# A change to a kernel

A Trainium2 kernel in Tile. Each change is traced through the code before it is run; then its result is given, and at the end why.

## The inputs

From the reference program:

~~~python
kernel_name = 'mk_adj_resnorm_d2_adj_512_70ba11'
def setup_inputs(seed: int = 0):
    np.random.seed(seed)
    _w = jnp.asarray
    def _rec_inputs():
        import jax
        import jax.numpy as jnp
        _gk = jax.random.key(seed)
        x = -0.0005207 + 1.001 * jax.random.normal(jax.random.fold_in(_gk, 1), (64, 256, 512), jnp.float32)
        _a = jax.random.bernoulli(jax.random.fold_in(_gk, 2), 0.0625, (64, 256, 256))
        _a = jnp.logical_or(_a, jnp.eye(256, dtype=bool))
        _af = _a.astype(jnp.float32)
        adj = _af
        _nm = jnp.ones((64, 256), dtype=bool)
        nodemask = _nm
        return x, adj, nodemask
    x, adj, nodemask = _rec_inputs()
    def _L0_gnn_setup():
        import jax, jax.numpy as jnp
        import numpy as np
        N = 4096
        F_IN = 512
        UNITS = 64
        HEADS = 8
        NEG_BIG = -10000000000.0
        key = jax.random.key(seed)
        ks = jax.random.split(key, 7)
        X = jax.random.normal(ks[0], (1, N, F_IN), dtype=jnp.float32)
        A = (jax.random.uniform(ks[1], (1, N, N)) < 0.008).astype(jnp.float32)
        A = jnp.maximum(A, jnp.eye(N, dtype=jnp.float32)[None])
        glorot = lambda k, shp: jax.random.uniform(k, shp, jnp.float32, -1.0, 1.0) * jnp.sqrt(6.0 / (shp[-2] + shp[-1]))
        W = glorot(ks[2], (HEADS, F_IN, UNITS))
        b = jnp.zeros((HEADS, UNITS), dtype=jnp.float32)
        a_self = glorot(ks[3], (HEADS, UNITS, 1))[..., 0]
        a_neigh = glorot(ks[4], (HEADS, UNITS, 1))[..., 0]
        return {'X': X, 'A': A, 'W': W, 'b': b, 'a_self': a_self, 'a_neigh': a_neigh}
    _L0_gnn_all = _L0_gnn_setup()
    _L0_gnn_in = {k: v for k, v in _L0_gnn_all.items() if k in ('W', 'b', 'a_self', 'a_neigh', )}
    del _L0_gnn_all
    def _L1_gnn_setup():
        import jax, jax.numpy as jnp
        import numpy as np
        HEADS = 8
        DIM_HEAD = 64
        LA = 0.33
        LD = 0.33
        LG = 0.33
        key = jax.random.key(seed)
        ks = jax.random.split(key, 6)
        B, N, D = (4, 1024, 512)
        inner = HEADS * DIM_HEAD
        x = jax.random.normal(ks[0], (B, N, D), jnp.float32)
        mask = jax.random.uniform(ks[1], (B, N)) < 0.9
        adjacency_mat = (jax.random.uniform(ks[2], (B, N, N)) < 0.05).astype(jnp.float32)
        distance_mat = jax.random.uniform(ks[3], (B, N, N), jnp.float32) * 5.0
        W_qkv = jax.random.normal(ks[4], (D, inner * 3), jnp.float32) * 0.02
        W_out = jax.random.normal(ks[5], (inner, D), jnp.float32) * 0.02
        b_out = jnp.zeros((D,), jnp.float32)
        return {'x': x, 'mask': mask, 'adjacency_mat': adjacency_mat, 'distance_mat': distance_mat, 'W_qkv': W_qkv, 'W_out': W_out, 'b_out': b_out}
    _L1_gnn_all = _L1_gnn_setup()
    _L1_gnn_in = {k: v for k, v in _L1_gnn_all.items() if k in ('W_qkv', 'W_out', 'b_out', )}
    del _L1_gnn_all
    return {
        "x": x,
        "adj": adj,
        "nodemask": nodemask,
        "L0_gnn_W": _L0_gnn_in["W"],
        "L0_gnn_b": _L0_gnn_in["b"],
        "L0_gnn_a_self": _L0_gnn_in["a_self"],
        "L0_gnn_a_neigh": _L0_gnn_in["a_neigh"],
        "L1_gnn_W_qkv": _L1_gnn_in["W_qkv"],
        "L1_gnn_W_out": _L1_gnn_in["W_out"],
        "L1_gnn_b_out": _L1_gnn_in["b_out"],
    }
~~~

## The kernel

This version passes the check below.

~~~python
from contextlib import ExitStack
import concourse.bass as bass
import concourse.tile as tile
from concourse import mybir
from concourse.masks import make_identity
from concourse._compat import with_exitstack
FT = mybir.dt.float32
U8 = mybir.dt.uint8
AF = mybir.ActivationFunctionType
ALU = mybir.AluOpType
AX = mybir.AxisListType
@with_exitstack
def kernel_body(
    ctx: ExitStack,
    tc: tile.TileContext,
    x: bass.AP,
    adj: bass.AP,
    nodemask: bass.AP,
    w0: bass.AP,
    b0: bass.AP,
    a_self: bass.AP,
    a_neigh: bass.AP,
    w_qkv: bass.AP,
    w_out: bass.AP,
    b_out: bass.AP,
    out: bass.AP,
):
    nc = tc.nc
    P = 128
    NB, N, F = x.shape
    H, _, U = w0.shape
    T = N // P
    C = F // P
    HG = H // 2
    UA = U + 1
    NEG = 1e10
    HIDE = 2.0**100
    TINY = 1e-30
    LA = 0.33
    L_BOTH = 0.33
    EPS = 1e-5
    consts = ctx.enter_context(tc.tile_pool(name="consts", bufs=1))
    io = ctx.enter_context(tc.tile_pool(name="io", bufs=3))
    work = ctx.enter_context(tc.tile_pool(name="work", bufs=2))
    small = ctx.enter_context(tc.tile_pool(name="small", bufs=4))
    dram = ctx.enter_context(
        tc.tile_pool(name="dram", bufs=3, space=bass.MemoryType.DRAM)
    )
    psum = ctx.enter_context(
        tc.tile_pool(name="psum", bufs=2, space=bass.MemoryType.PSUM)
    )
    def ps_tile(shape, name):
        return psum.tile(shape, FT, tag="mm", name=name, bufs=4)
    matmul = nc.tensor.matmul
    def transpose(dst, src):
        nc.tensor.transpose(dst, src, ident[: src.shape[0], : src.shape[0]])
    traced, last = set(), {}
    def in_order():
        new = []
        for ins in reversed(nc.cur_bb.bb.instructions):
            if ins.name in traced:
                break
            traced.add(ins.name)
            new.append(ins)
        for ins in reversed(new):
            if ins.engine in last:
                tc.add_manual_dep(
                    ins,
                    last[ins.engine],
                    mybir.DependencyInfo(
                        mybir.DependencyClass.NoSync, mybir.DependencyReason.DATA
                    ),
                    reason="order of the source",
                )
            last[ins.engine] = ins.name
    X, XB, ADJB, MROW = {}, {}, {}, {}
    B = 32
    Q = P // B
    def load_blocks(dst, src):
        for q in range(Q):
            nc.sync.dma_start(
                dst[q * B : (q + 1) * B],
                src.rearrange("(k r) (c q s) -> q r c k s", r=B, q=Q, s=B)[q],
            )
    def transpose_blocks(dst, src):
        nc.vector.transpose(
            dst.rearrange("p c n -> p (c n)"), src.rearrange("p c k s -> p (c k s)")
        )
    def load(b):
        if b > 0:
            XB[b] = io.tile([P, C, N // B, B], FT, tag="xb", name=f"xb_{b}", bufs=2)
            load_blocks(XB[b], x[b])
        ADJB[b] = io.tile([P, T, N // B, B], FT, tag="adj", name=f"adj_{b}", bufs=2)
        load_blocks(ADJB[b], adj[b])
        MROW[b] = io.tile([P, N], U8, tag="mask", name=f"mask_{b}", bufs=4)
        nc.sync.dma_start(MROW[b], nodemask[b].partition_broadcast(P))
    def load_rows(b):
        X[b] = io.tile([P, T, F], FT, tag="x", name=f"x_{b}", bufs=2)
        nc.sync.dma_start(X[b], x[b].rearrange("(t p) f -> p t f", p=P))
    load_rows(0)
    w0_sb = consts.tile([P, C, H, U], FT, name="w0_sb")
    a_bc = consts.tile([P, 2, F], FT, name="a_bc")
    mask_sb = io.tile([NB, N], U8, tag="mask", name="mask_sb", bufs=4)
    for c in range(C):
        nc.sync.dma_start(
            w0_sb[:, c], w0[:, c * P : (c + 1) * P, :].rearrange("h p u -> p h u")
        )
        if c == 0:
            nc.sync.dma_start(mask_sb, nodemask)
            for k, a in enumerate((a_self, a_neigh)):
                nc.sync.dma_start(
                    a_bc[:, k], a.rearrange("h u -> (h u)").partition_broadcast(P)
                )
    b0_bc = consts.tile([P, F], FT, name="b0_bc")
    nc.sync.dma_start(b0_bc, b0.rearrange("h u -> (h u)").partition_broadcast(P))
    load(0)
    if NB > 1:
        load(1)
    wqkv_sb = consts.tile([P, C, 3, H, U], FT, name="wqkv_sb")
    bo_bc = consts.tile([P, F], FT, name="bo_bc")
    wo_sb = consts.tile([P, C, F], FT, name="wo_sb")
    ident = consts.tile([P, P], FT, name="ident")
    make_identity(nc, ident)
    eps = consts.tile([P, 1], FT, name="eps")
    nc.vector.memset(eps, EPS)
    neg = consts.tile([P, 1], FT, name="neg")
    nc.vector.memset(neg, -NEG)
    ones = consts.tile([P, P // 4], FT, name="ones")
    nc.vector.memset(ones, 1.0 / LA)
    mhalf = consts.tile([P, T], FT, name="mhalf")
    nc.vector.memset(mhalf, -0.5)
    maskf = work.tile([NB, N], FT, tag="adjT", name="maskf", bufs=1)
    nc.vector.tensor_copy(maskf, mask_sb)
    pm = ps_tile([P, T, NB], "pm")
    for t in range(T):
        transpose(pm[:, t, :], maskf[:, t * P : (t + 1) * P])
    hide = consts.tile([P, T, NB], FT, name="hide")
    nc.vector.tensor_scalar(hide, pm, -1.0, HIDE, op0=ALU.add, op1=ALU.mult)
    m33 = consts.tile([P, T, NB], FT, name="m33")
    nc.vector.tensor_scalar_mul(m33, pm, L_BOTH)
    maskz = work.tile([NB, N], FT, tag="far", name="maskz", bufs=1)
    nc.vector.transpose(maskz, maskf)
    rowmask = consts.tile([P, NB // B, N // B, B], FT, name="rowmask")
    for g in range(NB // B):
        for k in range(Q):
            nc.sync.dma_start(
                rowmask[k * B : (k + 1) * B, g].rearrange("p i b -> p (i b)"),
                maskz[g * B : (g + 1) * B, :],
            )
    def load_weights1():
        for s in range(3):
            for c in range(C):
                nc.sync.dma_start(
                    wqkv_sb[:, c, s],
                    w_qkv[c * P : (c + 1) * P, :].rearrange(
                        "p (h s u) -> p s h u", s=3, u=U
                    )[:, s],
                )
        nc.sync.dma_start(bo_bc, b_out.partition_broadcast(P))
        nc.sync.dma_start(wo_sb, w_out.rearrange("(c p) f -> p c f", p=P))
        for c in range(C):
            nc.vector.tensor_scalar_mul(wqkv_sb[:, c, 0], wqkv_sb[:, c, 0], U**-0.5)
    def weighted(g, t, weights, v, b, what):
        av = ps_tile([P, HG, UA], f"av_{what}_{b}_{g}_{t}")
        for k in range(HG):
            h = g * HG + k
            for j in range(T):
                matmul(
                    av[:, k, :],
                    weights[h][:, j, t * P : (t + 1) * P],
                    v[:, j, h, :],
                    start=(j == 0),
                    stop=(j == T - 1),
                )
        return av
    def layernorm(dst, src, b, what):
        mv = small.tile([P, T, 2], FT, tag="mv", name=f"mv_{what}_{b}")
        for t in range(T):
            st = small.tile([P, 6], FT, tag="st", name=f"st_{what}_{b}_{t}")
            nc.vector.bn_stats(st, src[:, t, :])
            nc.vector.bn_aggr(mv[:, t, :], st)
        rstd = small.tile([P, T], FT, tag="rstd", name=f"rstd_{what}_{b}")
        nc.gpsimd.tensor_scalar_add(rstd, mv[:, :, 1], EPS)
        nc.gpsimd.tensor_tensor(rstd, rstd, mhalf, op=ALU.pow)
        def apply():
            shift = small.tile([P, T], FT, tag="shift", name=f"shift_{what}_{b}")
            nc.vector.scalar_tensor_tensor(
                shift, mv[:, :, 0], -1.0, rstd, op0=ALU.mult, op1=ALU.mult
            )
            for t in range(T):
                nc.scalar.activation(
                    dst[:, t, :],
                    src[:, t, :],
                    AF.Identity,
                    bias=shift[:, t : t + 1],
                    scale=rstd[:, t : t + 1],
                )
        return apply
    V0, GB, CCOL, AT, CT = {}, {}, {}, {}, {}
    def proj0(b):
        xT = work.tile([P, C, N], FT, tag="xT", name=f"xT_{b}")
        feat = work.tile([P, T, H, U], FT, tag="feat", name=f"feat_{b}", bufs=1)
        V0[b] = work.tile([P, T, H, UA], FT, tag="v0", name=f"v0_{b}", bufs=1)
        GB[b] = work.tile([P, H, N + 1], FT, tag="gb", name=f"gb_{b}", bufs=1)
        ecol = small.tile([P, T, 2, H], FT, tag="ecol", name=f"ecol_{b}", bufs=2)
        CCOL[b] = small.tile([P, T, H], FT, tag="ccol", name=f"ccol_{b}", bufs=2)
        wcol = small.tile([P, T, H], FT, tag="wcol", name=f"wcol_{b}", bufs=2)
        pa = work.tile([P, T, N], FT, tag="adjT", name=f"adjT_{b}", bufs=1)
        def adjacency():
            AT[b] = work.tile([P, T, N], FT, tag="at", name=f"at_{b}", bufs=1)
            CT[b] = work.tile([P, T, N], FT, tag="ct", name=f"ct_{b}", bufs=3)
            far = work.tile([P, T, N], FT, tag="far", name=f"far_{b}", bufs=1)
            nc.scalar.activation(far, pa, AF.Exp, scale=-1.0)
            nc.scalar.activation(AT[b], pa, AF.Exp, bias=neg, scale=NEG)
            nc.vector.tensor_add(CT[b], pa, far)
            mrow = small.tile([P, N], FT, tag="mf", name=f"mf_{b}", bufs=1)
            nc.gpsimd.tensor_copy(mrow, MROW[b])
            for j in range(T):
                nc.vector.scalar_tensor_tensor(
                    CT[b][:, j, :],
                    CT[b][:, j, :],
                    m33[:, j, b : b + 1],
                    mrow,
                    op0=ALU.mult,
                    op1=ALU.mult,
                )
            even = work.tile([P, N], FT, tag="far", name=f"even_{b}", bufs=1)
            nc.gpsimd.tensor_scalar(
                even, mrow, -LA / N, LA / N, op0=ALU.mult, op1=ALU.add
            )
            for j in range(T):
                nc.gpsimd.tensor_add(CT[b][:, j, :], CT[b][:, j, :], even)
        def from_rows():
            for t in range(T):
                pt = ps_tile([P, C, P], f"pt_{b}_{t}")
                for c in range(C):
                    transpose(pt[:, c, :], X[b][:, t, c * P : (c + 1) * P])
                nc.scalar.copy(xT[:, :, t * P : (t + 1) * P], pt)
        def rows():
            pr = ps_tile([H, 2, N], f"pr_{b}")
            for s in range(2):
                for t in range(T):
                    transpose(pr[:, s, t * P : (t + 1) * P], ecol[:, t, s, :])
            grow = small.tile([H, N + 1], FT, tag="grow", name=f"grow_{b}", bufs=1)
            nb = small.tile([H, 1], FT, tag="nb", name=f"nb_{b}", bufs=2)
            nc.vector.tensor_reduce(grow[:, N : N + 1], pr[:, 1, :], AX.X, ALU.max)
            nc.vector.tensor_scalar_mul(nb, grow[:, N : N + 1], -0.8)
            nc.scalar.activation(
                grow[:, :N], pr[:, 0, :], AF.Exp, bias=nb, scale=-0.8
            )
            nc.vector.tensor_scalar(
                grow[:, :N], grow[:, :N], 1.0, TINY, op0=ALU.min, op1=ALU.max
            )
            gs = dram.tile([H, N + 1], FT, tag="gs", name=f"gs_{b}")
            nc.sync.dma_start(gs, grow)
            nc.sync.dma_start(
                GB[b].rearrange("p h n -> p (h n)"),
                gs.rearrange("h n -> (h n)").partition_broadcast(P),
            )
        def columns():
            nd = small.tile([P, T, H], FT, tag="nd", name=f"nd_{b}", bufs=2)
            nc.vector.tensor_sub(
                nd,
                ecol[:, :, 1, :],
                GB[b][:, :, N].unsqueeze(1).to_broadcast([P, T, H]),
            )
            nc.scalar.activation(CCOL[b], nd, AF.Exp, scale=0.8)
            nc.scalar.activation(wcol, nd, AF.Exp, scale=0.2)
        def features(t):
            pf = ps_tile([P, F], f"pf_{b}_{t}")
            for c in range(C):
                matmul(
                    pf,
                    xT[:, c, t * P : (t + 1) * P],
                    w0_sb[:, c].rearrange("p h u -> p (h u)"),
                    start=(c == 0),
                    stop=(c == C - 1),
                )
            nc.vector.tensor_add(feat[:, t].rearrange("p h u -> p (h u)"), pf, b0_bc)
            prod = work.tile([P, 2, F], FT, tag="prod", name=f"prod_{b}_{t}", bufs=1)
            nc.vector.tensor_mul(prod, pf.unsqueeze(1).to_broadcast([P, 2, F]), a_bc)
            nc.vector.tensor_reduce(
                ecol[:, t],
                prod.rearrange("p s (h u) -> p s h u", u=U),
                AX.X,
                ALU.add,
            )
        def scaled(t):
            nc.gpsimd.tensor_mul(
                V0[b][:, t, :, :U],
                feat[:, t],
                wcol[:, t, :].unsqueeze(2).to_broadcast([P, H, U]),
            )
            nc.gpsimd.tensor_copy(V0[b][:, t, :, U], wcol[:, t, :])
        return dict(
            xT=lambda: transpose_blocks(xT, XB[b]),
            xT_rows=from_rows,
            aT=lambda: transpose_blocks(pa, ADJB[b]),
            rows=rows,
            columns=columns,
            adjacency=adjacency,
            features=features,
            scaled=scaled,
        )
    X1, NORM = {}, {}
    def attend0(b):
        o = work.tile([P, T, F], FT, tag="o", name=f"o0_{b}", bufs=1)
        pT = {}
        def weights(h):
            pT[h] = work.tile([P, T, N], FT, tag="pT", name=f"pT_{b}_{h}", bufs=8)
            for j in range(T):
                nc.vector.scalar_tensor_tensor(
                    pT[h][:, j, :],
                    GB[b][:, h, :N],
                    CCOL[b][:, j, h : h + 1],
                    AT[b][:, j, :],
                    op0=ALU.max,
                    op1=ALU.mult,
                )
        def values(g, t):
            av = weighted(g, t, pT, V0[b], b, "h0")
            rec = small.tile([P, HG], FT, tag="rec", name=f"rec0_{b}_{g}_{t}")
            nc.vector.reciprocal(rec, av[:, :, U])
            s = slice(g * HG * U, (g + 1) * HG * U)
            nc.vector.tensor_mul(
                o[:, t, s].rearrange("p (h u) -> p h u", u=U),
                av[:, :, :U],
                rec.unsqueeze(2).to_broadcast([P, HG, U]),
            )
        def end():
            X1[b] = io.tile([P, T, F], FT, tag="x1", name=f"x1_{b}", bufs=3)
            for t in range(T):
                nc.vector.scalar_tensor_tensor(
                    o[:, t, :], o[:, t, :], 0.0, X[b][:, t, :], op0=ALU.max, op1=ALU.add
                )
            NORM["l0", b] = layernorm(X1[b], o, b, "l0")
            X.pop(b)
        return dict(
            weights=weights, values=values, end=end, norm=lambda: NORM.pop(("l0", b))()
        )
    QK, V1 = {}, {}
    def proj1(b):
        hT = work.tile([P, C, N], FT, tag="xT", name=f"hT_{b}")
        QK[b] = work.tile([P, HG, 2, N], FT, tag="qk", name=f"qk_{b}", bufs=1)
        V1[b] = work.tile([P, T, H, U], FT, tag="v1", name=f"v1_{b}")
        hb = io.tile([P, C, N // B, B], FT, tag="hb", name=f"hb_{b}", bufs=1)
        hs = dram.tile([N, F], FT, tag="hs", name=f"hs_{b}")
        def rows_to_blocks():
            nc.sync.dma_start(hs.rearrange("(t p) f -> p t f", p=P), X1[b])
            load_blocks(hb, hs)
        def qk(g):
            pq = ps_tile([P, 2, N], f"pq_{b}_{g}")
            for s in range(2):
                for c in range(C):
                    matmul(
                        pq[:, s, :],
                        wqkv_sb[:, c, s, 2 * g : 2 * g + 2, :].rearrange(
                            "p h u -> p (h u)"
                        ),
                        hT[:, c, :],
                        start=(c == 0),
                        stop=(c == C - 1),
                    )
            nc.scalar.copy(QK[b][:, g], pq)
        def values(t):
            pv = ps_tile([P, F], f"pv_{b}_{t}")
            for c in range(C):
                matmul(
                    pv,
                    hT[:, c, t * P : (t + 1) * P],
                    wqkv_sb[:, c, 2].rearrange("p h u -> p (h u)"),
                    start=(c == 0),
                    stop=(c == C - 1),
                )
            nc.scalar.copy(V1[b][:, t].rearrange("p h u -> p (h u)"), pv)
        return dict(
            blocks=rows_to_blocks,
            hT=lambda: transpose_blocks(hT, hb),
            qk=qk,
            values=values,
        )
    PROBS, REC = {}, {}
    def softmax1(b):
        PROBS[b] = [
            work.tile([P, 2, T, N], FT, tag="p", name=f"p_{b}_{g}", bufs=4)
            for g in range(HG)
        ]
        both = {}
        def scores(g):
            pz = psum.tile([P, 2, T, N], FT, tag="sc", name=f"pz_{b}_{g}", bufs=2)
            for j in range(T):
                for r in range(2):
                    rows = slice(r * U, (r + 1) * U)
                    matmul(
                        pz[:, r, j, :],
                        QK[b][rows, g, 1, j * P : (j + 1) * P],
                        QK[b][rows, g, 0, :],
                        start=True,
                        stop=True,
                    )
            p = PROBS[b][g]
            for j in range(T):
                nc.scalar.activation(
                    p[:, :, j, :], pz[:, :, j, :], AF.Exp, bias=hide[:, j, b : b + 1]
                )
            both[g] = work.tile([P, 2, N], FT, tag="both", name=f"both_{b}_{g}", bufs=4)
            nc.vector.scalar_tensor_tensor(
                both[g], p[:, :, 0, :], TINY, p[:, :, 1, :], op0=ALU.add, op1=ALU.add
            )
        def sums(pd, g):
            for r in range(2):
                k = 2 * (g % 2) + r
                matmul(
                    pd[k * 32 : (k + 1) * 32, g // 2, :],
                    ones,
                    both[g][:, r, :],
                    start=True,
                    stop=True,
                    tile_position=(0, 32 * k),
                )
        PD = {}
        def row_sums():
            pd = ps_tile([P, 2, N], f"pd_{b}")
            for g in range(HG):
                sums(pd, g)
            PD[0] = pd
        def invert():
            K = 2 * N // B
            zd = work.tile([P, K, B], FT, tag="far", name=f"zd_{b}", bufs=1)
            nc.vector.transpose(
                zd.rearrange("p k s -> p (k s)"), PD[0].rearrange("p g n -> p (g n)")
            )
            inv = small.tile([P, K], FT, tag="inv", name=f"inv_{b}", bufs=2)
            nc.vector.reciprocal(inv, zd[:, :, 0])
            nc.vector.tensor_mul(
                inv.rearrange("p (g i) -> p g i", g=2),
                inv.rearrange("p (g i) -> p g i", g=2),
                rowmask[:, b // B, :, b % B].unsqueeze(1).to_broadcast([P, 2, N // B]),
            )
            nc.vector.tensor_copy(zd, inv.unsqueeze(2).to_broadcast([P, K, B]))
            rec = work.tile([P, 2, N], FT, tag="rec1", name=f"rec1_{b}", bufs=1)
            nc.vector.transpose(
                rec.rearrange("p g n -> p (g n)"), zd.rearrange("p k s -> p (k s)")
            )
            REC[b] = work.tile([P, 4, 2, N], FT, tag="rb", name=f"rb_{b}", bufs=1)
            rs = dram.tile([4, 2, N], FT, tag="rs", name=f"rs_{b}")
            nc.sync.dma_start(rs, rec[0:P:32])
            nc.sync.dma_start(
                REC[b].rearrange("p k g n -> p (k g n)"),
                rs.rearrange("k g n -> (k g n)").partition_broadcast(P),
            )
        return dict(scores=scores, sums=row_sums, invert=invert)
    def attend1(b):
        oT = work.tile([P, C, N], FT, tag="oT", name=f"oT_{b}", bufs=1)
        av = {}
        def weights(g):
            p, k = PROBS[b][g], 2 * (g % 2)
            nc.vector.tensor_mul(
                p,
                p,
                REC[b][:, k : k + 2, g // 2, :]
                .unsqueeze(2)
                .to_broadcast([P, 2, T, N]),
            )
            nc.vector.tensor_add(
                p, p, CT[b].unsqueeze(1).to_broadcast([P, 2, T, N])
            )
        def values(g):
            if g % 2 == 0:
                av[0] = ps_tile([P, 2, N], f"av1_{b}_{g}")
            for j in range(T):
                for r in range(2):
                    matmul(
                        av[0][r * U : (r + 1) * U, g % 2, :],
                        V1[b][:, j, 2 * g + r, :],
                        PROBS[b][g][:, r, j, :],
                        start=(j == 0),
                        stop=(j == T - 1),
                    )
            if g % 2 == 1:
                nc.scalar.copy(oT[:, g - 1 : g + 1, :], av[0])
        def residual():
            for t in range(T):
                nc.gpsimd.tensor_add(X1[b][:, t, :], X1[b][:, t, :], bo_bc)
        def project(t):
            po = ps_tile([P, F], f"po_{b}_{t}")
            for c in range(C):
                matmul(
                    po,
                    oT[:, c, t * P : (t + 1) * P],
                    wo_sb[:, c, :],
                    start=(c == 0),
                    stop=(c == C - 1),
                )
            nc.vector.tensor_add(X1[b][:, t, :], po, X1[b][:, t, :])
        def end():
            NORM["l1", b] = layernorm(X1[b], X1[b], b, "l1")
        def store():
            NORM.pop(("l1", b))()
            nc.sync.dma_start(out[b].rearrange("(t p) f -> p t f", p=P), X1[b])
        return dict(
            weights=weights, residual=residual, values=values, project=project, end=end, store=store
        )
    stages = dict(
        proj0=proj0, attend0=attend0, proj1=proj1, softmax1=softmax1, attend1=attend1
    )
    S = {}
    def do(stage, b, step, *args):
        if 0 <= b < NB:
            if (stage, b) not in S:
                S[stage, b] = stages[stage](b)
            S[stage, b][step](*args)
            in_order()
    def start():
        do("proj0", 0, "xT_rows")
        do("proj0", 0, "features", 0)
        do("proj0", 0, "features", 1)
        do("proj0", 0, "rows")
        do("proj0", 0, "aT")
        do("proj0", 0, "adjacency")
        do("proj0", 0, "columns")
        for t in range(T):
            do("proj0", 0, "scaled", t)
    def attention0_beside_projections1(b):
        do("proj1", b - 1, "qk", 0)
        if b + 2 < NB:
            load(b + 2)
        if b + 1 < NB:
            load_rows(b + 1)
        do("attend1", b - 3, "end")
        if b > 0:
            do("proj0", b, "columns")
            for t in range(T):
                do("proj0", b, "scaled", t)
        do("proj1", b - 1, "qk", 1)
        for h in range(H):
            do("attend0", b, "weights", h)
            if h == 0:
                do("attend1", b - 3, "store")
        do("proj1", b - 1, "qk", 2)
        do("attend1", b - 2, "weights", 0)
        do("attend0", b, "values", 0, 0)
        do("proj1", b - 1, "qk", 3)
        do("attend0", b, "values", 0, 1)
        do("attend1", b - 2, "weights", 1)
        do("proj1", b - 1, "values", 0)
        do("attend0", b, "values", 1, 0)
        do("proj0", b + 1, "xT")
        do("attend1", b - 2, "weights", 2)
        do("proj0", b + 1, "features", 0)
        do("attend1", b - 2, "weights", 3)
        do("attend0", b, "values", 1, 1)
        do("attend0", b, "end")
        do("proj0", b + 1, "aT")
        do("attend0", b, "norm")
        do("proj1", b, "blocks")
        do("attend1", b - 2, "residual")
        do("proj1", b - 1, "values", 1)
    def attention1_beside_projections0(b):
        for g in range(HG):
            do("attend1", b - 2, "values", g)
        do("proj0", b + 1, "adjacency")
        do("softmax1", b - 1, "scores", 0)
        do("softmax1", b - 1, "scores", 1)
        do("proj0", b + 1, "features", 1)
        do("softmax1", b - 1, "scores", 2)
        do("softmax1", b - 1, "scores", 3)
        do("attend1", b - 2, "project", 0)
        do("proj0", b + 1, "rows")
        do("proj1", b, "hT")
        do("attend1", b - 2, "project", 1)
        do("softmax1", b - 1, "sums")
        do("softmax1", b - 1, "invert")
    def end():
        b = NB - 1
        do("proj1", b, "qk", 0)
        do("attend1", b - 2, "end")
        do("attend1", b - 2, "store")
        do("proj1", b, "qk", 1)
        for g in range(HG):
            do("attend1", b - 1, "weights", g)
        do("proj1", b, "qk", 2)
        do("proj1", b, "qk", 3)
        for g in range(HG):
            do("attend1", b - 1, "values", g)
        do("softmax1", b, "scores", 0)
        do("softmax1", b, "scores", 1)
        do("proj1", b, "values", 0)
        do("softmax1", b, "scores", 2)
        do("softmax1", b, "scores", 3)
        do("attend1", b - 1, "residual")
        do("attend1", b, "residual")
        do("proj1", b, "values", 1)
        do("softmax1", b, "sums")
        do("softmax1", b, "invert")
        do("attend1", b - 1, "project", 0)
        do("attend1", b - 1, "project", 1)
        do("attend1", b - 1, "end")
        do("attend1", b - 1, "store")
        for g in range(HG):
            do("attend1", b, "weights", g)
            do("attend1", b, "values", g)
        do("attend1", b, "project", 0)
        do("attend1", b, "project", 1)
        do("attend1", b, "end")
        do("attend1", b, "store")
    in_order()
    start()
    load_weights1()
    in_order()
    for b in range(NB):
        attention0_beside_projections1(b)
        attention1_beside_projections0(b)
    end()
_INS = [
    "x",
    "adj",
    "nodemask",
    "L0_gnn_W",
    "L0_gnn_b",
    "L0_gnn_a_self",
    "L0_gnn_a_neigh",
    "L1_gnn_W_qkv",
    "L1_gnn_W_out",
    "L1_gnn_b_out",
]
def kernel(**inputs):
    import numpy as _np
    import concourse.bacc as _bacc
    import concourse.tile as _tile
    from concourse import mybir as _mybir
    from concourse.bass_utils import run_bass_kernel_spmd as _run
    nc = _bacc.Bacc("TRN2", target_bir_lowering=False, num_devices=1)
    arrays, args = {}, []
    for name in _INS:
        a = _np.ascontiguousarray(inputs[name])
        if a.dtype == _np.bool_:
            a = a.view(_np.uint8)
        arrays[f"in_{name}_dram"] = a
        args.append(
            nc.dram_tensor(
                f"in_{name}_dram",
                a.shape,
                _mybir.dt.from_np(a.dtype),
                kind="ExternalInput",
            ).ap()
        )
    args.append(
        nc.dram_tensor(
            "out_0_dram", inputs["x"].shape, _mybir.dt.float32, kind="ExternalOutput"
        ).ap()
    )
    with _tile.TileContext(nc) as tc:
        kernel_body(tc, *args)
    r = _run(nc, [arrays], core_ids=[0])
    return r.results[0]["out_0_dram"]
~~~

## The check

Each version is built for the chip and then run in the instruction-level simulator with its race detector on. The run must end, and the outputs must be finite and agree with the reference within bounds. A version can fail by a data race, a semaphore race, a deadlock, NaN or inf, wrong values, a read of memory that it has not written, or a refusal by the build. The simulator fills memory that was never written with NaN and refuses most reads of bytes that still belong to an earlier tile. Tile gives a tile its slot at its first write; tiles of one tag take their slots in the order in which the code first writes them, while other ready work may be reordered; a deadlock over slots is found when the kernel is built.

## Change 1, to the kernel above

~~~diff
--- before.py
+++ after.py
@@ -33,6 +33,7 @@
     C = F // P
     HG = H // 2
     UA = U + 1
+    UX = U + 2
     NEG = 1e10
     HIDE = 2.0**100
     TINY = 1e-30
@@ -98,24 +99,27 @@
         X[b] = io.tile([P, T, F], FT, tag="x", name=f"x_{b}", bufs=2)
         nc.sync.dma_start(X[b], x[b].rearrange("(t p) f -> p t f", p=P))
     load_rows(0)
-    w0_sb = consts.tile([P, C, H, U], FT, name="w0_sb")
-    a_bc = consts.tile([P, 2, F], FT, name="a_bc")
+    w0_sb = consts.tile([P, C, H, UX], FT, name="w0_sb")
+    a_bc = work.tile([P, 2, H, U], FT, tag="p", name="a_bc", bufs=4)
     mask_sb = io.tile([NB, N], U8, tag="mask", name="mask_sb", bufs=4)
     for c in range(C):
         nc.sync.dma_start(
-            w0_sb[:, c], w0[:, c * P : (c + 1) * P, :].rearrange("h p u -> p h u")
+            w0_sb[:, c, :, :U],
+            w0[:, c * P : (c + 1) * P, :].rearrange("h p u -> p h u"),
         )
         if c == 0:
             nc.sync.dma_start(mask_sb, nodemask)
             for k, a in enumerate((a_self, a_neigh)):
                 nc.sync.dma_start(
-                    a_bc[:, k], a.rearrange("h u -> (h u)").partition_broadcast(P)
-                )
-    b0_bc = consts.tile([P, F], FT, name="b0_bc")
-    nc.sync.dma_start(b0_bc, b0.rearrange("h u -> (h u)").partition_broadcast(P))
+                    a_bc[:, k].rearrange("p h u -> p (h u)"),
+                    a.rearrange("h u -> (h u)").partition_broadcast(P),
+                )
+    b0_bc = consts.tile([P, H, UX], FT, name="b0_bc")
+    nc.vector.memset(b0_bc, 0.0)
+    nc.sync.dma_start(
+        b0_bc[:, :, :U], b0.rearrange("h u -> (h u)").partition_broadcast(P)
+    )
     load(0)
-    if NB > 1:
-        load(1)
     wqkv_sb = consts.tile([P, C, 3, H, U], FT, name="wqkv_sb")
     bo_bc = consts.tile([P, F], FT, name="bo_bc")
     wo_sb = consts.tile([P, C, F], FT, name="wo_sb")
@@ -129,6 +133,14 @@
     nc.vector.memset(ones, 1.0 / LA)
     mhalf = consts.tile([P, T], FT, name="mhalf")
     nc.vector.memset(mhalf, -0.5)
+    for c in range(C):
+        prod = work.tile([P, 2, H, U], FT, tag="p", name=f"wa_{c}", bufs=4)
+        nc.vector.tensor_mul(
+            prod, w0_sb[:, c, :, :U].unsqueeze(1).to_broadcast([P, 2, H, U]), a_bc
+        )
+        nc.vector.tensor_reduce(
+            w0_sb[:, c, :, U:].rearrange("p h s -> p s h"), prod, AX.X, ALU.add
+        )
     maskf = work.tile([NB, N], FT, tag="adjT", name="maskf", bufs=1)
     nc.vector.tensor_copy(maskf, mask_sb)
     pm = ps_tile([P, T, NB], "pm")
@@ -168,12 +180,12 @@
                 matmul(
                     av[:, k, :],
                     weights[h][:, j, t * P : (t + 1) * P],
-                    v[:, j, h, :],
+                    v[:, j, h, :UA],
                     start=(j == 0),
                     stop=(j == T - 1),
                 )
         return av
-    def layernorm(dst, src, b, what):
+    def layernorm(src, b, what):
         mv = small.tile([P, T, 2], FT, tag="mv", name=f"mv_{what}_{b}")
         for t in range(T):
             st = small.tile([P, 6], FT, tag="st", name=f"st_{what}_{b}_{t}")
@@ -189,7 +201,7 @@
             )
             for t in range(T):
                 nc.scalar.activation(
-                    dst[:, t, :],
+                    src[:, t, :],
                     src[:, t, :],
                     AF.Identity,
                     bias=shift[:, t : t + 1],
@@ -199,12 +211,9 @@
     V0, GB, CCOL, AT, CT = {}, {}, {}, {}, {}
     def proj0(b):
         xT = work.tile([P, C, N], FT, tag="xT", name=f"xT_{b}")
-        feat = work.tile([P, T, H, U], FT, tag="feat", name=f"feat_{b}", bufs=1)
-        V0[b] = work.tile([P, T, H, UA], FT, tag="v0", name=f"v0_{b}", bufs=1)
+        V0[b] = work.tile([P, T, H, UX], FT, tag="v0", name=f"v0_{b}", bufs=1)
         GB[b] = work.tile([P, H, N + 1], FT, tag="gb", name=f"gb_{b}", bufs=1)
-        ecol = small.tile([P, T, 2, H], FT, tag="ecol", name=f"ecol_{b}", bufs=2)
         CCOL[b] = small.tile([P, T, H], FT, tag="ccol", name=f"ccol_{b}", bufs=2)
-        wcol = small.tile([P, T, H], FT, tag="wcol", name=f"wcol_{b}", bufs=2)
         pa = work.tile([P, T, N], FT, tag="adjT", name=f"adjT_{b}", bufs=1)
         def adjacency():
             AT[b] = work.tile([P, T, N], FT, tag="at", name=f"at_{b}", bufs=1)
@@ -240,7 +249,7 @@
             pr = ps_tile([H, 2, N], f"pr_{b}")
             for s in range(2):
                 for t in range(T):
-                    transpose(pr[:, s, t * P : (t + 1) * P], ecol[:, t, s, :])
+                    transpose(pr[:, s, t * P : (t + 1) * P], V0[b][:, t, :, U + s])
             grow = small.tile([H, N + 1], FT, tag="grow", name=f"grow_{b}", bufs=1)
             nb = small.tile([H, 1], FT, tag="nb", name=f"nb_{b}", bufs=2)
             nc.vector.tensor_reduce(grow[:, N : N + 1], pr[:, 1, :], AX.X, ALU.max)
@@ -261,37 +270,30 @@
             nd = small.tile([P, T, H], FT, tag="nd", name=f"nd_{b}", bufs=2)
             nc.vector.tensor_sub(
                 nd,
-                ecol[:, :, 1, :],
+                V0[b][:, :, :, U + 1],
                 GB[b][:, :, N].unsqueeze(1).to_broadcast([P, T, H]),
             )
             nc.scalar.activation(CCOL[b], nd, AF.Exp, scale=0.8)
-            nc.scalar.activation(wcol, nd, AF.Exp, scale=0.2)
+            nc.scalar.activation(V0[b][:, :, :, U], nd, AF.Exp, scale=0.2)
         def features(t):
-            pf = ps_tile([P, F], f"pf_{b}_{t}")
-            for c in range(C):
-                matmul(
-                    pf,
-                    xT[:, c, t * P : (t + 1) * P],
-                    w0_sb[:, c].rearrange("p h u -> p (h u)"),
-                    start=(c == 0),
-                    stop=(c == C - 1),
-                )
-            nc.vector.tensor_add(feat[:, t].rearrange("p h u -> p (h u)"), pf, b0_bc)
-            prod = work.tile([P, 2, F], FT, tag="prod", name=f"prod_{b}_{t}", bufs=1)
-            nc.vector.tensor_mul(prod, pf.unsqueeze(1).to_broadcast([P, 2, F]), a_bc)
-            nc.vector.tensor_reduce(
-                ecol[:, t],
-                prod.rearrange("p s (h u) -> p s h u", u=U),
-                AX.X,
-                ALU.add,
-            )
+            for g in range(2):
+                s = slice(g * HG, (g + 1) * HG)
+                pf = ps_tile([P, HG, UX], f"pf_{b}_{t}_{g}")
+                for c in range(C):
+                    matmul(
+                        pf,
+                        xT[:, c, t * P : (t + 1) * P],
+                        w0_sb[:, c, s],
+                        start=(c == 0),
+                        stop=(c == C - 1),
+                    )
+                nc.vector.tensor_add(V0[b][:, t, s], pf, b0_bc[:, s])
         def scaled(t):
             nc.gpsimd.tensor_mul(
                 V0[b][:, t, :, :U],
-                feat[:, t],
-                wcol[:, t, :].unsqueeze(2).to_broadcast([P, H, U]),
-            )
-            nc.gpsimd.tensor_copy(V0[b][:, t, :, U], wcol[:, t, :])
+                V0[b][:, t, :, :U],
+                V0[b][:, t, :, U : U + 1].to_broadcast([P, H, U]),
+            )
         return dict(
             xT=lambda: transpose_blocks(xT, XB[b]),
             xT_rows=from_rows,
@@ -304,7 +306,6 @@
         )
     X1, NORM = {}, {}
     def attend0(b):
-        o = work.tile([P, T, F], FT, tag="o", name=f"o0_{b}", bufs=1)
         pT = {}
         def weights(h):
             pT[h] = work.tile([P, T, N], FT, tag="pT", name=f"pT_{b}_{h}", bufs=8)
@@ -318,22 +319,28 @@
                     op1=ALU.mult,
                 )
         def values(g, t):
+            if b not in X1:
+                X1[b] = io.tile([P, T, F], FT, tag="x1", name=f"x1_{b}", bufs=3)
             av = weighted(g, t, pT, V0[b], b, "h0")
             rec = small.tile([P, HG], FT, tag="rec", name=f"rec0_{b}_{g}_{t}")
             nc.vector.reciprocal(rec, av[:, :, U])
             s = slice(g * HG * U, (g + 1) * HG * U)
             nc.vector.tensor_mul(
-                o[:, t, s].rearrange("p (h u) -> p h u", u=U),
+                X1[b][:, t, s].rearrange("p (h u) -> p h u", u=U),
                 av[:, :, :U],
                 rec.unsqueeze(2).to_broadcast([P, HG, U]),
             )
         def end():
-            X1[b] = io.tile([P, T, F], FT, tag="x1", name=f"x1_{b}", bufs=3)
             for t in range(T):
                 nc.vector.scalar_tensor_tensor(
-                    o[:, t, :], o[:, t, :], 0.0, X[b][:, t, :], op0=ALU.max, op1=ALU.add
-                )
-            NORM["l0", b] = layernorm(X1[b], o, b, "l0")
+                    X1[b][:, t, :],
+                    X1[b][:, t, :],
+                    0.0,
+                    X[b][:, t, :],
+                    op0=ALU.max,
+                    op1=ALU.add,
+                )
+            NORM["l0", b] = layernorm(X1[b], b, "l0")
             X.pop(b)
         return dict(
             weights=weights, values=values, end=end, norm=lambda: NORM.pop(("l0", b))()
@@ -479,6 +486,31 @@
                     )
             if g % 2 == 1:
                 nc.scalar.copy(oT[:, g - 1 : g + 1, :], av[0])
+        PO = {}
+        def values_project(g):
+            pav = ps_tile([P, N], f"av1_{b}_{g}")
+            for j in range(T):
+                for r in range(2):
+                    matmul(
+                        pav[r * U : (r + 1) * U, :],
+                        V1[b][:, j, 2 * g + r, :],
+                        PROBS[b][g][:, r, j, :],
+                        start=(j == 0),
+                        stop=(j == T - 1),
+                    )
+            nc.scalar.copy(oT[:, g, :], pav)
+            if g == 0:
+                PO[0] = psum.tile([P, T, F], FT, tag="sc", name=f"po_{b}", bufs=2)
+            for t in range(T):
+                matmul(
+                    PO[0][:, t, :],
+                    oT[:, g, t * P : (t + 1) * P],
+                    wo_sb[:, g, :],
+                    start=(g == 0),
+                    stop=(g == C - 1),
+                )
+                if g == C - 1:
+                    nc.vector.tensor_add(X1[b][:, t, :], PO[0][:, t, :], X1[b][:, t, :])
         def residual():
             for t in range(T):
                 nc.gpsimd.tensor_add(X1[b][:, t, :], X1[b][:, t, :], bo_bc)
@@ -494,12 +526,18 @@
                 )
             nc.vector.tensor_add(X1[b][:, t, :], po, X1[b][:, t, :])
         def end():
-            NORM["l1", b] = layernorm(X1[b], X1[b], b, "l1")
+            NORM["l1", b] = layernorm(X1[b], b, "l1")
         def store():
             NORM.pop(("l1", b))()
             nc.sync.dma_start(out[b].rearrange("(t p) f -> p t f", p=P), X1[b])
         return dict(
-            weights=weights, residual=residual, values=values, project=project, end=end, store=store
+            weights=weights,
+            residual=residual,
+            values=values,
+            values_project=values_project,
+            project=project,
+            end=end,
+            store=store,
         )
     stages = dict(
         proj0=proj0, attend0=attend0, proj1=proj1, softmax1=softmax1, attend1=attend1
@@ -513,8 +551,8 @@
             in_order()
     def start():
         do("proj0", 0, "xT_rows")
-        do("proj0", 0, "features", 0)
-        do("proj0", 0, "features", 1)
+        for t in range(T):
+            do("proj0", 0, "features", t)
         do("proj0", 0, "rows")
         do("proj0", 0, "aT")
         do("proj0", 0, "adjacency")
@@ -540,20 +578,20 @@
         do("proj1", b - 1, "qk", 2)
         do("attend1", b - 2, "weights", 0)
         do("attend0", b, "values", 0, 0)
+        do("proj0", b + 1, "xT")
         do("proj1", b - 1, "qk", 3)
+        do("attend1", b - 2, "weights", 1)
         do("attend0", b, "values", 0, 1)
-        do("attend1", b - 2, "weights", 1)
         do("proj1", b - 1, "values", 0)
+        do("attend1", b - 2, "weights", 2)
+        do("attend1", b - 2, "weights", 3)
         do("attend0", b, "values", 1, 0)
-        do("proj0", b + 1, "xT")
-        do("attend1", b - 2, "weights", 2)
-        do("proj0", b + 1, "features", 0)
-        do("attend1", b - 2, "weights", 3)
         do("attend0", b, "values", 1, 1)
         do("attend0", b, "end")
-        do("proj0", b + 1, "aT")
+        do("proj0", b + 1, "features", 0)
         do("attend0", b, "norm")
         do("proj1", b, "blocks")
+        do("proj0", b + 1, "aT")
         do("attend1", b - 2, "residual")
         do("proj1", b - 1, "values", 1)
     def attention1_beside_projections0(b):
@@ -567,10 +605,10 @@
         do("softmax1", b - 1, "scores", 3)
         do("attend1", b - 2, "project", 0)
         do("proj0", b + 1, "rows")
+        do("softmax1", b - 1, "sums")
+        do("softmax1", b - 1, "invert")
         do("proj1", b, "hT")
         do("attend1", b - 2, "project", 1)
-        do("softmax1", b - 1, "sums")
-        do("softmax1", b - 1, "invert")
     def end():
         b = NB - 1
         do("proj1", b, "qk", 0)
@@ -581,31 +619,31 @@
             do("attend1", b - 1, "weights", g)
         do("proj1", b, "qk", 2)
         do("proj1", b, "qk", 3)
-        for g in range(HG):
-            do("attend1", b - 1, "values", g)
         do("softmax1", b, "scores", 0)
         do("softmax1", b, "scores", 1)
         do("proj1", b, "values", 0)
         do("softmax1", b, "scores", 2)
         do("softmax1", b, "scores", 3)
+        for g in range(HG):
+            do("attend1", b - 1, "values", g)
+        do("softmax1", b, "sums")
+        do("softmax1", b, "invert")
         do("attend1", b - 1, "residual")
         do("attend1", b, "residual")
         do("proj1", b, "values", 1)
-        do("softmax1", b, "sums")
-        do("softmax1", b, "invert")
         do("attend1", b - 1, "project", 0)
         do("attend1", b - 1, "project", 1)
         do("attend1", b - 1, "end")
         do("attend1", b - 1, "store")
         for g in range(HG):
             do("attend1", b, "weights", g)
-            do("attend1", b, "values", g)
-        do("attend1", b, "project", 0)
-        do("attend1", b, "project", 1)
+            do("attend1", b, "values_project", g)
         do("attend1", b, "end")
         do("attend1", b, "store")
     in_order()
     start()
+    if NB > 1:
+        load(1)
     load_weights1()
     in_order()
     for b in range(NB):
~~~

### Trace

1. The hunks in order, with NB=64, N=256, F=512, H=8, U=64, T=2, C=4, HG=4.
- `UX = U + 2` is 66.
- `w0_sb` grows to [P,4,8,66]; `a_bc` moves to work tag "p"; `b0_bc` becomes [P,8,66] with a memset and a DMA into `[:, :, :U]`; `load(1)` leaves the setup.
- New loop `wa_{c}` in tag "p" (4 slots): the product w0*a is reduced into `w0_sb[:, c, :, U:]`.
- `weighted` reads `v[:, j, h, :UA]`; `layernorm` works in place.
- `feat`, `ecol`, `wcol`, `prod` go; V0 (bufs=1) holds features, both scores and the weight column.
- `rows`, `columns`, `features`, `scaled` are rewritten on V0; `pf` is [P,4,66] in tag "mm".
- `o` of `attend0` goes; X1 (bufs=3) is first written in `values`.
- `values_project` is new: `pav` in "mm", `PO` in "sc" (2 slots).
- The orders of the main loop and `end()` change; `load(1)` now follows `start()`.

2. Setup in tag "p". `a_bc` is first written by DMA and takes one of four 4096-byte slots (2*8*64*4). `wa_0`, `wa_1`, `wa_2` take the other three. Does `wa_3` wait for ever? It takes the slot of `wa_0`, whose last reader is the `tensor_reduce` of c=0, earlier on VectorE. After the product of c=3 `a_bc` is free. Closed.

3. The reduce. `prod` is [P,2,8,64], reduced over the last axis to [P,2,8]; the output `w0_sb[:, c, :, U:].rearrange("p h s -> p s h")` is [P,2,8], with s=0 the self vector. Column 64 of each head is W·a_self and column 65 W·a_neigh. The old `prod` used `pf` without the bias; `b0_bc` has zeros in columns 64 and 65 from the memset, so the scores agree. The DMA of b0 overlaps the memset's tile, and Tile tracks that write-after-write dependence.

4. The b0 DMA. The destination `b0_bc[:, :, :U]` is [128,8,64], and the source after `"h u -> (h u)"` and `partition_broadcast(P)` is [128,512]. Both name 512 elements per partition in the same order. Whether the builder accepts unequal ranks is not shown by any printed line; this stays open and is not used for the verdict.

5. `features`. `pf` takes 4*66*4 = 1056 bytes, inside one 2 KiB bank, which is the limit the Trainium skill's PSUM page sets for one matmul output. The moving operand `w0_sb[:, c, s]` is 264 contiguous columns. The sum goes to `V0[b][:, t, s]`, [P,4,66], matching `b0_bc[:, s]`. Closed.

6. V0 has one slot. Is V0[b+1] written while V0[b] is still needed? The first write is `do("proj0", b + 1, "features", 0)`, placed after all four `do("attend0", b, "values", ...)`. At b=0, b=30 and b=62 the readers of V0[b] therefore precede it in source order. `rows` reads U and U+1 after both features calls; `columns` reads column U+1 and then overwrites column U, whose transpose precedes. `scaled` multiplies `:U` by column U. Column U is the denominator column, as `UA` expects. Closed.

7. X1 has three slots. X1[b] is first written at `values(0,0)`. X1[b-3] is stored at h==0 of the same step, before that. X1[b-2] and X1[b-1] hold the other two. X[b] is still read in `end` before its pop. The in-place norm reads statistics before `apply` writes. Closed.

8. `load(1)` after `start()`: XB[1] is read by `xT` in step b=0, after it. `adj_1` takes the second slot, and the mask tag holds `mask_sb`, `mask_0`, `mask_1` out of four. Closed.

9. `values_project`. `PO[0]` is 2*512*4 = 4096 bytes, one bank per t, so the groups for t=0 and t=1, open at once across g, have separate zero regions. In `pav` the r=0 and r=1 groups write partitions 0-63 and 64-127, different quadrants. oT[:, g] holds heads 2g and 2g+1, matching rows g*128 onward of `w_out`. The `residual` call for b precedes the final add. Closed.

10. The main loop's moves. `sums` and `invert` of b-1 come before `hT` of b; `zd` in tag "far" has one slot, and `far_{b+1}` and `even_{b+1}` are finished in `adjacency` before it. Tag "p" in the loop: `do("attend1", b - 2, "values", g)` for all g stands first in `attention1_beside_projections0`, before `do("softmax1", b - 1, "scores", 0)`. So the four p tiles of b-2 are freed before those of b-1 are written. Closed for the loop.

11. The same tag in `end()`, b=63. The last loop step ran `scores` for 62, so `p_62_0` to `p_62_3` hold all four slots (`bufs=4`). `end()` runs `do("attend1", b - 1, "weights", g)` on them, then `do("softmax1", b, "scores", 0)`. The old text had `do("attend1", b - 1, "values", g)` before the scores; the new one has it after `scores` 3. Does `p_63_0` have a slot? Its first write is the activation `p[:, :, j, :]` on ScalarE, which needs the release of a p tile of 62. Their last readers are the matmuls of `values` for 62, with `PROBS[b][g][:, r, j, :]` as the operand.

12. Can those matmuls go ahead of the scores? `in_order()` after each `do` adds an edge from each instruction to the previous one of its engine. On TensorE the order is scores 0 (`pz_63_0`), scores 1 (`pz_63_1`), `proj1` values, scores 2 (`pz_63_2`), scores 3, then values of 62.
- `pz_63_2` needs one of the two "sc" slots.
- The one of `pz_63_0` is freed by the activations that write `p_63_0`.
- Those need a "p" slot, freed by the values matmuls of 62.
- Those stand behind scores 2 on TensorE.

The cycle is closed. The slot of `pz_63_1` does not help, because its reader writes `p_63_1`, which also needs a p slot.

13. Could an unused slot break it? Setup used tag "p" for five tiles, all long released, and the tag has four slots in total; 62's four tiles all have pending readers. The VectorE weights of 62 finish but do not release. The `residual` and `sums` calls come later and add nothing. The cycle does not depend on timing.

14. Forecast. The setup, V0, X1 and `values_project` all close; the b0 DMA of step 4 is left open and only a small risk of an earlier refusal. The certain fault is in `end()`: scores of 63 need the p slots that only values of 62, ordered behind them on TensorE, can free. The expected result is a deadlock over slots, found when the kernel is built.

Verdict before the run: it deadlocks (chance of passing: 3 in 100).

### Result

The version deadlocked.

~~~text
DeadlockException: Deadlock detected!
Tile p_63_0_22377 (needed by I-22386, InstActivation from kernel.py::410) is waiting for a slot of tag 'p' of pool 'work' (bufs=4); all of that tag's slots are held by p_62_0_22239, p_62_1_22240, p_62_2_22241, p_62_3_22242.
Tile pz_63_2_22405 (needed by I-22406, InstMatmult from kernel.py::401) is waiting for a slot of tag 'sc' of pool 'psum' (bufs=2); all of that tag's slots are held by pz_63_0_22381, pz_63_1_22390.
If the tiles on a line above must be live at the same time, raise bufs= for their tag or give some of them another tag.
  line 691, in kernel: with _tile.TileContext(nc) as tc:
~~~

## Trying a fix

Steps 11 and 12 found this fault: `p_63_0` finds all four slots of tag `p` held by `p_62_0` to `p_62_3`, while `pz_63_2` waits for `sc`. The values loop of image 62 must precede `scores` 0 in `end()`.

~~~diff
--- before.py
+++ after.py
@@ -620,4 +620,6 @@
         do("proj1", b, "qk", 2)
         do("proj1", b, "qk", 3)
+        for g in range(HG):
+            do("attend1", b - 1, "values", g)
         do("softmax1", b, "scores", 0)
         do("softmax1", b, "scores", 1)
@@ -625,6 +627,4 @@
         do("softmax1", b, "scores", 2)
         do("softmax1", b, "scores", 3)
-        for g in range(HG):
-            do("attend1", b - 1, "values", g)
         do("softmax1", b, "sums")
         do("softmax1", b, "invert")
~~~

The matmuls that read `p_62_0` to `p_62_3` now precede every score of 63 on TensorE, so each `p_63` tile gets a slot and its activation frees `sc` for `pz_63_2`. No tile is added. The `mm` tiles of the values are freed by ScalarE copies ahead of the exponentials, and `oT` of 61 is already read. What remains is a fault of the simulator stage that the deadlock hid, in the reused V0 or the b0 DMA. Chance of passing: 91 in 100.

The patched version passed the check.

The run confirms that the moved values loop cures the deadlock and that no hidden fault fails the check; the patched version was not run on a chip. "must precede `scores` 0" is too strong for the whole loop: values g before scores g would also do. The patch adds somewhat more order than that and gives up the change's placing of the values of 62 behind the scores of 63. The rest of the change stays.

## Why change 1 failed

The rule comes from the code: `bufs=4` and `bufs=2` bound the two tags, and `in_order()` gives each instruction an edge to the previous one of its engine. A slot wait therefore cannot be met by a reader queued behind the waiter, or behind another instruction whose own wait depends on that one: `p_63_0` waits on ScalarE, and the readers that would free its slot stand on TensorE behind the matmul that waits for `pz_63_2`. Before the change, `end()` ran all four `values` of `b - 1` ahead of scores 0, as the loop does one step apart, so every p tile's readers stood before the next writer.

On a chip. The build stops while the instructions are being ordered, so no program exists and nothing reaches a chip.

The trace in hindsight. The forecast was right. Steps 11 and 12 decided it, and they hold. Recounted: a p tile is 2*2*256*4 = 4096 bytes, `pf` is 4*66*4 = 1056 bytes, and setup used tag "p" for 1+4 = 5 tiles. Step 4's doubt about the ranks of the `b0_bc[:, :, :U]` DMA is settled: the patched version keeps that line and passes. Steps 2 to 10, apart from that doubt, closed the setup, V0, X1 and `values_project`; that code stands unchanged in the patched version.

To carry over. When a reorder moves the last readers of a full tag behind the next writers of that tag, and each engine is pinned to source order, follow every slot wait through the other tags back to the moved readers, in the epilogue as well as in the loop.
